# A change to a kernel

A Trainium2 kernel in raw Bass. Each change is traced through the code before it is run; then its result is given, and at the end why.

## The inputs

From the reference program:

~~~python
kernel_name = 'mk_gps_d1_gnn_r8_7016b1'
~~~

The reference program's inputs, by name, type and shape:

~~~text
x: float32 [6250, 256]
src: int32 [200000]
dst: int32 [200000]
L0_gnn_mask_embed: float32 [256]
L0_gnn_Wl: float32 [3, 256, 256]
L0_gnn_Wr: float32 [3, 256, 256]
L0_gnn_b: float32 [3, 256]
L0_gnn_gamma: float32 [3, 256]
L0_gnn_beta: float32 [3, 256]
L0_gnn_rmean: float32 [3, 256]
L0_gnn_rvar: float32 [3, 256]
L0_mix_wq: float32 [256, 256]
L0_mix_wk: float32 [256, 256]
L0_mix_wv: float32 [256, 256]
L0_mix_wo: float32 [256, 256]
L0_mix_bo: float32 [256]
L0_mix_ln_k_g: float32 [64]
L0_mix_ln_k_b: float32 [64]
L0_mix_ln_v_g: float32 [64]
L0_mix_ln_v_b: float32 [64]
L0_ffn_gate_w: float32 [256, 16]
L0_ffn_gate_b: float32 [16]
L0_ffn_w1: float32 [16, 256, 512]
L0_ffn_b1: float32 [16, 512]
L0_ffn_w2: float32 [16, 512, 256]
L0_ffn_b2: float32 [16, 256]
L0_ffn_gamma: float32 [256]
L0_ffn_beta: float32 [256]
~~~

## The kernel

This version passes the check below. Parts that the changes do not touch are left out, as marked.

~~~python
from contextlib import ExitStack, contextmanager
import concourse.bass as bass
from concourse import mybir
F32, F32R, BF16 = mybir.dt.float32, mybir.dt.float32r, mybir.dt.bfloat16
I32 = mybir.dt.int32
U32 = mybir.dt.uint32
ALU = mybir.AluOpType
ACT = mybir.ActivationFunctionType
X_AXIS = mybir.AxisListType.X
P = 128
N, D, EDGES, LAYERS = 6250, 256, 200000, 3
HALVES = D // P
# ... lines 13 to 20 left out
GROUP = 8
QUADS = 4
ECHUNKS = -(-EDGES // P)
ITERS = -(-ECHUNKS // (GROUP * QUADS))
# ... lines 25 to 31 stand in the diff
BATCHES = 12
SLOTS = 4
HEADS, HEAD = 4, 64
E, FF = 16, 512
# ... lines 36 to 41 left out
    def sem(name):
        taken.append(nc.alloc_semaphore(name))
        return taken[-1]
# ... lines 45 to 49 left out
        self.eng, self.sem, self.base, self.k, self.at = eng, sem, 0, 0, 0
# ... lines 51 to 59 left out
class Count:
# ... lines 61 to 64 left out
    def value(self, times=1, over=1):
# ... lines 66 to 71 left out
def after(eng, sem, count, times=1, over=1):
    v = count.value(times, over)
# ... lines 74 to 84 left out
class StepCount:
    def __init__(self, eng, sem, per, first):
        self.eng, self.sem, self.per, self.first = eng, sem, per, first
    def begin(self, t):
        self.at, self.k = (t + -self.first).value(times=self.per), 0
# ... lines 90 to 95 left out
    def finish(self):
        if self.k < self.per:
            self.eng.sem_inc(self.sem, self.per - self.k)
def rows(ap):
    return ap[0:FULL * P, :].rearrange("(t p) w -> p t w", p=P)
def index_stage(nc, mem, src, dst):
    with ExitStack() as ctx:
        sb = lambda n, s, d: ctx.enter_context(nc.sbuf_tensor(n, s, d))
        sem = ctx.enter_context(stage_semaphores(nc))
        s_sb, d_sb = sb("src_rows", [P, ETILES, P], I32), sb("dst_rows", [P, ETILES, P], I32)
# ... lines 106 to 111 stand in the diff
        rrows, rcols = rest // P, rest % P
        with nc.Block() as block:
            @block.sync
            def _(sp):
                sp.dma_start(mem.cf[:], mem.cf_dram).then_inc(const_in, 16)
                sp.dma_start(mem.ci[:], mem.ci_dram).then_inc(const_in, 16)
                sp.wait_ge(cleared, 2)
                for t, a in ((s_sb, src), (d_sb, dst)):
                    sp.dma_start(t[:, 0:full, :], a[0:full * P * P].rearrange("(i q p) -> q i p", q=P, p=P)).then_inc(loaded, 16)
                    sp.dma_start(t[0:rrows, full, :], a[full * P * P:full * P * P + rrows * P].rearrange("(q p) -> q p", p=P)).then_inc(loaded, 16)
                    sp.dma_start(t[rrows:rrows + 1, full, 0:rcols], a[EDGES - rcols:EDGES].rearrange("(q p) -> q p", q=1)).then_inc(loaded, 16)
                sp.wait_ge(moved, 1)
                for k in range(4):
                    m = FULL // 4
                    sp.dma_start(mem.xk[:, k * m:(k + 1) * m, :], rows(mem.x)[:, k * m:(k + 1) * m, :]).then_inc(x_in, 16)
                sp.dma_start(mem.xk[0:TAIL, FULL, :], mem.x[FULL * P:N, :]).then_inc(x_in, 16)
# ... lines 128 to 133 stand in the diff
            def _(pool):
                nc.gpsimd.memset(mem.zeros[:], 0.0)
                nc.gpsimd.memset(mem.minus_half[:], -0.5)
                nc.gpsimd.memset(mem.xk[:, FULL, :], 0.0).then_inc(moved, 1)
            @block.vector
            def _(dve):
                step = Steps(dve, own)
                nc.vector.memset(s_sb[:, full, :], 0).then_inc(cleared, 1)
# ... lines 142 to 147 stand in the diff
                step(nc.vector.tensor_scalar(s_sb[:], s_sb[:], P - 1, TILE_BITS + COL_BITS, ALU.bitwise_and, ALU.logical_shift_left))
                step(nc.vector.tensor_tensor(a2[:], a2[:], a3[:], ALU.bitwise_or))
                step(nc.vector.tensor_tensor(a2[:], a2[:], d_sb[:], ALU.bitwise_or))
                step(nc.vector.tensor_tensor(s_sb[:], s_sb[:], a2[:], ALU.bitwise_or))
                step(nc.vector.tensor_tensor(s_sb[:, full, :], s_sb[:, full, :], mem.pad_and, ALU.bitwise_and))
                nc.vector.tensor_tensor(s_sb[:, full, :], s_sb[:, full, :], mem.pad_or, ALU.bitwise_or).then_inc(cells_ready, 1)
                for i in range(ETILES):
                    if i % 4 == 0:
# ... lines 156 to 163 stand in the diff
                    if i % 4 == 3 or i == ETILES - 1:
                        last.then_inc(flipped, 1)
def mix_stage(nc, mem, w):
    with ExitStack() as ctx:
        sb = lambda n, s, d: ctx.enter_context(nc.sbuf_tensor(n, s, d))
        sem = ctx.enter_context(stage_semaphores(nc))
        bank, h, xk, ident = mem.bank, mem.h, mem.xk, mem.ident
# ... lines 171 to 199 left out
        with nc.Block() as block:
            @block.sync
            def _(sp):
# ... lines 203 to 206 left out
                for b in range(P // HEAD):
                    for k, n in enumerate(("ln_v_g", "ln_v_b")):
# ... lines 209 to 212 left out
            def _(pe):
# ... lines 214 to 233 left out
                def add(u):
                    tail = u.n is None and u.c == FULL
                    r, j = TAIL if tail else P, u.slot(2)
                    after(pe, kvn_ready, u + 1)
                    for a in range(HALVES):
                        nc.tensor.matmul(bank[7][:, a * V:a * V + P + 1], kvn[0:r, j, HALVES + a, 0:P], kvn[0:r, j, a, :],
                                         start=False, stop=tail, skip_group_check=True)
                        last = nc.tensor.matmul(bank[7][:, K_COL + a:K_COL + a + 1], kvn[0:r, j, a, 0:P], kvn[0:r, j, a, P:P + 1],
                                                start=False, stop=tail, skip_group_check=True)
                    last.then_inc(kv_added, 1)
                pe.wait_ge(zero_kv, 3)
                def step(t):
                    if (t + 2).exists(TILES):
                        flip(t + 2)
                    if (t + 1).exists(TILES):
                        product(t + 1)
                    if (t + -2).exists(TILES):
                        add(t + -2)
                first_pass(pe, step)
                pe.wait_ge(k_sum_ready, 1)
                for a in range(HALVES):
                    last = nc.tensor.matmul(bank[2][:, a * P:(a + 1) * P], k_sum[:, a, :], ident, start=True, stop=True)
# ... lines 256 to 266 left out
                def flip_again(u):
                    after(pe, xs2, u + 1)
                    after(pe, xt2, u + -1)
                    for a in range(HALVES):
                        last = nc.tensor.transpose(bank[3 + u.slot(2)][:, a * P:(a + 1) * P], xs[:, u.slot(4), a * P:(a + 1) * P], ident)
# ... lines 272 to 280 left out
                def step(t):
                    if (t + 1).exists(TILES):
                        flip_again(t + 1)
                    if t.exists(TILES):
                        mix(t)
                second_pass(pe, step)
            @block.scalar
            def _(act):
                act.wait_ge(w_in, 64)
                act.wait_ge(b_in, 16 * B_LOADS)
                for c in range(CHUNKS):
                    dest = mem.counts[c * CELL_CHUNK:(c + 1) * CELL_CHUNK].rearrange("(p s) -> p s", p=P)
                    act.dma_start(dest[:, 0:TILES * CHUNK].rearrange("p (r m) -> p r m", r=7),
                                  mem.zeros[:].rearrange("p (r m) -> p r m", r=1).to_broadcast([P, 7, 7 * CHUNK])).then_inc(mem.counts_zeroed, 16)
# ... lines 295 to 301 stand in the diff
                def flip_out(u):
                    after(act, xs_flipped, u + 1)
                    after(act, kv_ps, u + -1)
# ... lines 305 to 309 left out
                def step(t):
                    if (t + 2).exists(TILES):
                        flip_out(t + 2)
                        keep(t + 2)
                    if (t + 1).exists(TILES):
                        square(t + 1)
# ... lines 316 to 318 left out
                def again(u):
                    after(act, fl2, u + -3)
                    nc.scalar.copy(xs[:, u.slot(4), :], h[:, u.value(), :]).then_inc(xs2, 1)
# ... lines 322 to 325 left out
                def step(t):
                    if (t + 2).exists(TILES):
                        again(t + 2)
                    if (t + 1).exists(TILES):
                        out(t + 1)
# ... lines 331 to 338 left out
                def step(t):
                    if t.exists(TILES):
                        after(pool, head_var, t + 1)
                        power(nc, mem, hs[:, t.slot(4), :], 2 * HEADS).then_inc(head_rstd, 1)
                first_pass(pool, step)
            @block.vector
            def _(dve):
# ... lines 346 to 362 left out
                def normalise(u):
# ... lines 364 to 366 left out
                    nc.vector.tensor_scalar(xs[:, u.slot(4), :], xk[:, t, :], mean[:, bass.ds(t, 1)], rstd[:, bass.ds(t, 1)], ALU.subtract, ALU.mult).then_inc(xs_ready, 1)
                def scale(u):
# ... lines 369 to 372 left out
                    nc.vector.tensor_tensor(kvn[:, u.slot(2), :, 0:P].rearrange("p b (h d) -> p b h d", d=HEAD),
                                            blocks(kv_bank[u.slot(4)][:, :]), factor, ALU.mult).then_inc(kvn_ready, 1)
                def step(t):
                    own_step.begin(t)
                    if (t + 3).exists(TILES):
                        normalise(t + 3)
                    v = hs[:, t.slot(4), :]
                    if t.exists(TILES):
                        after(dve, sq_ready, t + 1)
                        own_step.issue(nc.vector.tensor_reduce(v, sq[:, t.slot(2), :].rearrange("p (g d) -> p g d", d=HEAD), X_AXIS, ALU.add))
                    if (t + -1).exists(TILES):
                        scale(t + -1)
                    if t.exists(TILES):
                        dve.wait_ge(own_tiles, own_step.at + own_step.k)
                        nc.vector.tensor_scalar(v, v, 1.0 / HEAD, EPS, ALU.mult, ALU.add).then_inc(head_var, 1)
                    own_step.finish()
# ... lines 389 to 404 left out
                for r, a in blocks:
                    last = nc.vector.scalar_tensor_tensor(out=kvb[r, a, r], in0=k_shift[r, :], scalar=v_part[r, a:a + 1], in1=kvb[r, a, r], op0=ALU.mult, op1=ALU.add)
# ... lines 407 to 410 left out
                nc.vector.tensor_scalar(kvb[:], kvb[:], 1.0 / N, None, ALU.mult).then_inc(kvb_ready, 1)
# ... lines 412 to 419 left out
                def step(t):
                    if t.exists(TILES):
                        after(dve, mixed, t + 1)
                        x = xk[:, t.value(), :]
                        nc.vector.tensor_tensor(x, bank[5 + t.slot(2)][:, 0:D], x, ALU.add).then_inc(mix_read, 1)
                second_pass(dve, step)
def ln_rows(nc, dve, step, stats, mean, rstd, tmp, var_ready, rstd_ready, width=D):
# ... lines 427 to 429 left out
    step(nc.vector.tensor_scalar(mean[:], mean[:], 0.5, None, ALU.mult))
    step(nc.vector.tensor_tensor(tmp[:], tmp[:], tmp[:], ALU.mult))
    step(nc.vector.tensor_tensor(rstd[:], v_e, v_o, ALU.add))
    step(nc.vector.tensor_scalar(tmp[:], tmp[:], 0.25, EPS, ALU.mult, ALU.add))
    nc.vector.scalar_tensor_tensor(out=rstd[:], in0=rstd[:], scalar=1.0 / width, in1=tmp[:], op0=ALU.mult, op1=ALU.add).then_inc(var_ready, 1)
# ... lines 435 to 437 left out
def scatter_stage(nc, mem):
    with ExitStack() as ctx:
        sb = lambda n, s, d: ctx.enter_context(nc.sbuf_tensor(n, s, d))
        sem = ctx.enter_context(stage_semaphores(nc))
        bank = mem.bank
        key_rows, key_bits = sb("key_rows", [P, GROUP * P], I32), sb("key_bits", [P, GROUP * P], BF16)
        masked = sb("key_masked", [P, GROUP * P], I32)
        dup_f, dup_in = sb("dup_mask_f", [P, GROUP * P], F32), sem("dup_mask_in")
        dup_mask = sb("dup_mask", [P, GROUP * P], BF16)
        equal = sb("equal", [P, 4, GROUP * P], BF16)
        value = sb("cell_value", [P, QUADS, GROUP], F32)
        earlier, is_dup = sb("earlier", [P, QUADS, GROUP], F32), sb("is_dup", [P, QUADS, GROUP], I32)
        cell = sb("cell_slot", [P, QUADS, GROUP], I32)
        lane, tile_no, bits_a, bits_b = (sb(n, [P, ETILES * P], F32 if n[:1] == "d" else I32) for n in ("dst_lane", "dst_tile", "bits_a", "bits_b"))
        iota = sb("iota_f", [P, P], F32)
        hot_lane, hot_tile = sb("hot_lane", [P, QUADS, GROUP, P], BF16), sb("hot_tile", [P, QUADS, GROUP, TILES], BF16)
        bias15 = sb("bias15", [P, 1], F32)
        keys_in, bits_ready, own, cleared = sem("keys_in"), sem("bits_ready"), sem("scatter_own"), sem("hot_cleared")
# ... lines 456 to 462 stand in the diff
        with nc.Block() as block:
            @block.sync
            def _(sp):
                rows4 = mem.cells_dram[0:ITERS * GQ * P].rearrange("(n q m) -> n q m", q=QUADS, m=GROUP * P)
                sp.dma_start(dup_f[:], mem.dup_mask_dram).then_inc(dup_in, 16)
                sp.dma_start(rows(mem.xm_dram), mem.xk[:, 0:FULL, :]).then_inc(xm_out, 16)
                sp.dma_start(mem.xm_dram[FULL * P:N, :], mem.xk[0:TAIL, FULL, :]).then_inc(xm_out, 16)
                sp.dma_start(mem.h[0:1, 0, :], mem.mask_embed.rearrange("(o d) -> o d", o=1)).then_inc(xm_out, 16)
                slots = mem.slot_rows.rearrange("(p t) d -> p (t d)", p=P)
                whole = XT * D // (7 * CHUNK)
                sp.dma_start(slots[:, 0:whole * 7 * CHUNK].rearrange("p (r m) -> p r m", r=whole),
                             mem.zeros[:].rearrange("p (r m) -> p r m", r=1).to_broadcast([P, whole, 7 * CHUNK])).then_inc(xm_out, 16)
                sp.dma_start(slots[:, whole * 7 * CHUNK:], mem.zeros[:, 0:XT * D - whole * 7 * CHUNK]).then_inc(xm_out, 16)
                with sp.Fori(0, ITERS) as n:
                    sp.wait_ge(masked_done, n + CREDIT)
                    for q in range(QUADS):
                        sp.dma_start(key_rows[32 * q:32 * q + 32, :], rows4[n][q].partition_broadcast(32)).then_inc(keys_in, 16)
                sp.wait_ge(xm_out, 16 * 5)
# ... lines 481 to 495 stand in the diff
                pe.sem_inc(hots_used, CREDIT)
                pe.wait_ge(cleared, 5)
                nc.tensor.matmul(deg_ps, hot_lane[:, 2, 0, :], hot_tile[:, 2, 0, :], start=True, stop=False, skip_group_check=True)
                def degrees(q):
                    for i in range(GROUP):
                        last = nc.tensor.matmul(deg_ps, hot_lane[:, q, i, :], hot_tile[:, q, i, :], start=False, stop=False, skip_group_check=True)
                    last.then_inc(hots_used, 1)
                with pe.Fori(0, ITERS) as n:
                    pe.wait_ge(bits_ready, n + 1)
                    for q in range(QUADS):
                        for i in range(GROUP):
                            k = GROUP * q + i
# ... lines 508 to 513 left out
                        pe.wait_ge(hots, QUADS * n + q + 1)
                        degrees((q + 2) % QUADS)
                pe.wait_ge(hots, QUADS * ITERS + 1)
                degrees(2)
                pe.wait_ge(hots, QUADS * ITERS + 2)
                degrees(3)
                nc.tensor.matmul(deg_ps, hot_lane[:, 3, 0, :], mem.zero_bf[:, 0:TILES], start=False, stop=True, skip_group_check=True).then_inc(deg_done, 1)
            @block.scalar
            def _(act):
                act.sem_inc(equals, 2)
                act.wait_ge(cleared, 5)
                with act.Fori(0, ITERS) as n:
                    for q in range(QUADS):
                        act.wait_ge(retired, QUADS * n + q + 1)
                        for i in range(GROUP):
                            k = GROUP * q + i
                            act.wait_ge(dots, GQ * n + k + 1 + CREDIT)
                            act.wait_ge(dups, GQ * n + k + 1)
                            nc.scalar.activation(equal[:, k % 4, :], pair(k), ACT.Relu, bias=bias15[:], scale=2.0,
                                                 accum_out=value[:, q, i:i + 1]).then_inc(equals, 1)
            @block.vector
# ... lines 535 to 541 stand in the diff
                nc.vector.memset(hot_tile[:, 2:4], 0.0).then_inc(cleared, 1)
                nc.vector.memset(mem.zero_bf[:], 0.0).then_inc(cleared, 1)
                nc.vector.memset(bias15[:], -15.0).then_inc(cleared, 1)
# ... lines 545 to 554 left out
                with dve.Fori(0, ITERS) as n:
                    step.loop(n, QUADS)
                    dve.wait_ge(keys_in, 64 * n + 64)
                    nc.vector.tensor_tensor(masked[:], key_rows[:], mem.bit_mask.to_broadcast([P, GROUP * P]), ALU.bitwise_and).then_inc(masked_done, 1)
                    dve.wait_ge(masked_done, n + 1 + CREDIT)
                    dve.wait_ge(dots, GQ * n + CREDIT)
                    nc.vector.tensor_scalar(key_bits[:], masked[:], 0.0, 0.5, ALU.not_equal, ALU.subtract).then_inc(bits_ready, 1)
                    for q in range(QUADS):
                        for i in range(GROUP):
                            k = GROUP * q + i
                            dve.wait_ge(equals, GQ * n + k + 3)
                            nc.vector.scalar_tensor_tensor(out=equal[:, k % 4, 0:(i + 1) * P], in0=equal[:, k % 4, 0:(i + 1) * P], scalar=1.0,
                                                           in1=dup_mask[:, (GROUP - 1 - i) * P:], op0=ALU.mult, op1=ALU.mult,
                                                           accum_out=earlier[:, q, i:i + 1]).then_inc(dups, 1)
                        cols = bass.ds(n * GQ + q * GROUP, GROUP)
                        dve.wait_ge(hots_used, QUADS * n + q + CREDIT)
                        flat = lambda t, m: t[:, cols].rearrange("p (g o) -> p g o", o=1).to_broadcast([P, GROUP, m])
                        row = lambda m: iota[:, 0:m].rearrange("p (o j) -> p o j", o=1).to_broadcast([P, GROUP, m])
                        nc.vector.tensor_tensor(hot_lane[:, q], flat(lane, P), row(P), ALU.is_equal)
                        nc.vector.tensor_tensor(hot_tile[:, q], flat(tile_no, TILES), row(TILES), ALU.is_equal).then_inc(hots, 1)
                        dve.wait_ge(dups, GQ * n + GROUP * q + GROUP + 4)
                        dve.wait_ge(retired, QUADS * n + q + 1)
# ... lines 577 to 583 stand in the diff
                step(nc.vector.reduce_max(mem.top[:, 0:1], mem.rdeg[:], X_AXIS))
                nc.vector.reciprocal(mem.rdeg[:], mem.rdeg[:])
def largest_degree(nc, mem):
    with ExitStack() as ctx:
        flipped, topped = (ctx.enter_context(nc.semaphore(n)) for n in ("top_flipped", "topped"))
        with nc.Block() as block:
            @block.tensor
            def _(pe):
                nc.tensor.transpose(mem.bank[0][0:1, 0:P], mem.top[:, 0:1], mem.ident).then_inc(flipped, 1)
            @block.vector
            def _(dve):
                dve.wait_ge(flipped, 1)
                nc.vector.reduce_max(mem.top[0:1, 1:2], mem.bank[0][0:1, 0:P], X_AXIS).then_inc(topped, 1)
                dve.wait_ge(topped, 1)
                nc.vector.tensor_copy(mem.top_int[0:1, 0:1], mem.top[0:1, 1:2])
def gnn_layer(nc, mem, layer, g):
    with ExitStack() as ctx:
        sb = lambda n, s, d: ctx.enter_context(nc.sbuf_tensor(f"{n}_{layer}", s, d))
        new_sem = ctx.enter_context(stage_semaphores(nc))
        sem = lambda n: new_sem(f"{n}_{layer}")
        bank, h, hi, lo = mem.bank, mem.h, mem.h_hi, mem.h_lo
# ... lines 605 to 608 left out
        landed = [sem(f"counts_in{k}") for k in range(SLOTS)]
# ... lines 610 to 612 left out
        with nc.Block() as block:
            @block.sync
            def _(sp):
                def load(n, b):
                    s0, m = batch_tiles(b)
                    k = b % SLOTS
                    if isinstance(n, int) and n == CHUNKS:
                        cells = mem.counts[CHUNKS * CELL_CHUNK:(CHUNKS + 1) * CELL_CHUNK].rearrange("(p s j) -> p s j", p=P, j=CHUNK)[:, s0:s0 + m, 0:P]
                        dest = mem.slot[k][:, 0:m * P].rearrange("p (s j) -> p s j", j=P)
                    else:
                        cells = mem.counts[0:CHUNKS * CELL_CHUNK].rearrange("(n p s) -> n p s", n=CHUNKS, p=P)[n][:, s0 * CHUNK:(s0 + m) * CHUNK]
                        dest = mem.slot[k][:, 0:m * CHUNK]
                    sp.dma_start(dest.bitcast(F32), cells).then_inc(landed[k], 16)
# ... lines 626 to 629 left out
                for i, name in enumerate(("rvar", "gamma", "b", "rmean", "beta")):
# ... lines 631 to 643 left out
            def _(pe):
                pe.sem_inc(z_ps, CREDIT)
# ... lines 646 to 671 left out
                def chunk(n, width, ty):
                    tiles = width // P
                    pe.wait_ge(agg_out, HALVES * n + CREDIT)
                    for b in range(BATCHES):
                        s0, m = batch_tiles(b)
                        pe.wait_ge(split, (s0 + m - 1) // 7 + 1)
                        pe.wait_ge(landed[b % SLOTS], 16 * (BATCHES // SLOTS) * n + 16 * (b // SLOTS + 1))
# ... lines 679 to 728 left out
            def _(dve):
                step = Steps(dve, own)
                dve.sem_inc(z_read, 2)
                dve.sem_inc(agg_out, CREDIT)
# ... lines 733 to 752 left out
                def finish(n, i, t):
# ... lines 754 to 756 left out
                    nc.vector.scalar_tensor_tensor(out=z1, in0=z[:, D:2 * D], scalar=mem.rdeg[:, bass.ds(t, 1)], in1=z1,
                                                   op0=ALU.mult, op1=ALU.add).then_inc(z_read, 1)
# ... lines 759 to 771 left out
def router_stage(nc, mem, f):
    with ExitStack() as ctx:
        sb = lambda n, s, d: ctx.enter_context(nc.sbuf_tensor(n, s, d))
        sem = ctx.enter_context(stage_semaphores(nc))
        bank, h = mem.bank, mem.h
# ... lines 777 to 784 left out
        counts, counts_i, ends = sb("e_counts", [P, E], F32), sb("e_counts_i", [P, E], I32), sb("e_ends", [P, E], F32)
        room, w_e = xm[:].rearrange("p t d -> p (t d)"), E * 2 * TILES
        before, place, keep = (room[:, k * w_e:(k + 1) * w_e].rearrange("p (e m) -> p e m", e=E) for k in range(3))
# ... lines 788 to 795 left out
        with nc.Block() as block:
# ... lines 797 to 809 left out
            def _(pe):
                pe.sem_inc(flipped, CREDIT)
# ... lines 812 to 851 left out
            def _(dve):
                step = Steps(dve, own)
                dve.sem_inc(logit_read, CREDIT)
# ... lines 855 to 862 left out
                def normalise(j, n, t):
                    dve.wait_ge(flipped, 2 * n + CREDIT)
                    nc.vector.tensor_scalar(xs[:, j, :], h[:, t, :], mem.mean[:, bass.ds(t, 1)], mem.rstd[:, bass.ds(t, 1)], ALU.subtract, ALU.mult).then_inc(xs_ready, 1)
# ... lines 866 to 931 left out
def dispatch_stage(nc, mem, f):
    with ExitStack() as ctx:
        sb = lambda n, s, d: ctx.enter_context(nc.sbuf_tensor(n, s, d))
        sem = ctx.enter_context(stage_semaphores(nc))
        xs, where = sb("dispatch_rows", [P, 4, D], F32), sb("dispatch_slot", [P, 4, 2], I32)
        ready, turn = sem("dispatch_ready"), sem("dispatch_turn")
        sent = [sem(f"dispatch_sent{j}") for j in range(4)]
        with nc.Block() as block:
# ... lines 940 to 945 left out
            def _(dve):
                def prepare(u):
# ... lines 948 to 950 left out
                    nc.vector.tensor_copy(where[:, j, :], mem.slots[:, t, :]).then_inc(ready, 1)
                four_steps(dve, 0, FULL, 4, prepare)
            @block.gpsimd
            def _(pool):
                def send(u):
# ... lines 956 to 958 left out
                    pool.sem_inc(turn, 1)
                    for k in range(2):
                        pool.indirect_dma_start(out=mem.slot_rows, out_offset=bass.IndirectOffsetOnAxis(ap=where[0:r, j, k:k + 1], axis=0),
                                                in_=xs[0:r, j, :], in_offset=None).then_inc(sent[j], 16)
# ... lines 963 to 965 left out
def expert_stage(nc, mem):
    with ExitStack() as ctx:
        sb = lambda n, s, d: ctx.enter_context(nc.sbuf_tensor(n, s, d))
        sem = ctx.enter_context(stage_semaphores(nc))
        bank = mem.bank
# ... lines 971 to 985 left out
        with nc.Block() as block:
            @block.sync
            def _(sp):
                for j in range(4):
                    sp.dma_start(xs[:, j, :], load_v[j]).then_inc(x_in[j], 16)
                def step(t):
                    if (t + 6).exists(XT) and (t + 2).exists(XT):
                        after(sp, flipped, t + 3)
                        j = (t + 6).slot(4)
                        sp.dma_start(xs[:, j, :], load_v[(t + 6).value()]).then_inc(x_in[j], 16)
                    if (t + -1).exists(XT):
                        after(sp, y_ready, t)
                        j = (t + -1).slot(2)
                        sp.dma_start(store_v[(t + -1).value()], y[:, j, :]).then_inc(y_out[j], 16)
# ... lines 1000 to 1003 left out
            def _(pe):
                pe.wait_ge(mem.b1_in, 16)
                nc.tensor.transpose(bank[7][:, 0:E * FT], mem.b1_rows[:], mem.ident[0:E * FT, 0:E * FT]).then_inc(b1_flipped, 1)
# ... lines 1007 to 1039 left out
                def step(t):
                    if (t + 2).exists(XT):
                        rows_flip(t + 2)
                    if (t + 1).exists(XT):
                        first_product(t + 1)
                    if t.exists(XT):
                        hidden_flip(t)
                    if (t + -1).exists(XT):
                        second_product(t + -1)
# ... lines 1049 to 1067 left out
                def step(t):
                    if (t + 2).exists(XT):
                        rows_out(t + 2)
                    if t.exists(XT):
                        hidden_out(t)
                    if (t + -1).exists(XT):
                        result_out(t + -1)
# ... lines 1075 to 1091 left out
                def step(t):
                    if (t + 1).exists(XT):
                        hidden_keep(t + 1)
                    if t.exists(XT):
                        hidden_out(t)
                run(dve, step)
def combine_stage(nc, mem, f, out):
    with ExitStack() as ctx:
        sb = lambda n, s, d: ctx.enter_context(nc.sbuf_tensor(n, s, d))
        sem = ctx.enter_context(stage_semaphores(nc))
        bank, h = mem.bank, mem.h
        gamma, beta, b2 = sb("ffn_gamma", [P, D], F32), sb("ffn_beta", [P, D], F32), sb("ffn_b2", [E, D], F32)
        rows_in, where = sb("gathered", [P, 4, 2, D], F32), sb("gather_slot", [P, 4, 2], I32)
# ... lines 1105 to 1116 left out
        with nc.Block() as block:
            @block.sync
            def _(sp):
# ... lines 1120 to 1123 left out
                def step(t):
                    u = t + -1
                    if not u.exists(TILES):
                        return
                    after(sp, res_ready, u + 1)
                    if u.n is None and u.c == FULL:
                        sp.dma_start(out[FULL * P:N, :], res[0:TAIL, u.slot(4), :]).then_inc(stored[u.slot(4)], 16)
                    else:
                        sp.dma_start(out_v[u.value()], res[:, u.slot(4), :]).then_inc(stored[u.slot(4)], 16)
# ... lines 1133 to 1136 left out
            def _(pool):
                def gather(u):
# ... lines 1139 to 1141 left out
                    pool.sem_inc(turn, 1)
                    for k in range(2):
                        pool.indirect_dma_start(out=rows_in[0:r, j, k, :], out_offset=None, in_=mem.slot_out,
                                                in_offset=bass.IndirectOffsetOnAxis(ap=where[0:r, j, k:k + 1], axis=0)).then_inc(gathered[j], 16)
                def step(t):
                    if (t + 3).exists(TILES):
                        gather(t + 3)
                    if t.exists(TILES):
                        after(pool, var_ready, t + 1)
                        power(nc, mem, mv[:, t.slot(2), 1:2], 1).then_inc(rstd_ready, 1)
                run(pool, step)
            @block.tensor
            def _(pe):
                pe.wait_ge(in_b, 48)
                def flip(u):
                    after(pe, weigh_ready, u + 1)
                    after(pe, wT_ready, u + -1)
                    nc.tensor.transpose(bank[u.slot(2)][0:E, 0:P], wrow[:, u.slot(4), :], mem.ident).then_inc(w_flipped, 1)
# ... lines 1160 to 1163 left out
                def step(t):
                    if (t + 2).exists(TILES):
                        flip(t + 2)
                    if (t + 1).exists(TILES):
                        bias(t + 1)
                run(pe, step)
            @block.scalar
            def _(act):
                act.wait_ge(offset_ready, 1)
                def step(t):
                    u = t + 2
                    if not u.exists(TILES):
                        return
                    after(act, res_ready, u + -3)
                    nc.scalar.activation(acc[:, u.slot(4), :], h[:, u.value(), :], ACT.Identity, scale=mem.rstd[:, bass.ds(u.value(), 1)],
                                         bias=offset[:, bass.ds(u.value(), 1)]).then_inc(acc_set, 1)
                    after(act, w_flipped, u + 1)
                    after(act, bias_ps, u + -1)
                    nc.scalar.copy(wT[:, u.slot(2), :], bank[u.slot(2)][0:E, 0:P]).then_inc(wT_ready, 1)
                run(act, step)
            @block.vector
            def _(dve):
                nc.vector.scalar_tensor_tensor(out=offset[:], in0=mem.mean[:], scalar=-1.0, in1=mem.rstd[:], op0=ALU.mult, op1=ALU.mult).then_inc(offset_ready, 1)
                own_step = StepCount(dve, own, 7, FIRST)
                dve.wait_ge(in_b, 48)
                def ask(u):
# ... lines 1190 to 1192 left out
                    nc.vector.tensor_copy(where[:, u.slot(4), :], mem.slots[:, t, :]).then_inc(where_ready, 1)
                def step(t):
                    own_step.begin(t)
                    if (t + 3).exists(TILES):
                        ask(t + 3)
                    u, now, before = t + -1, t.exists(TILES), (t + -1).exists(TILES)
                    a, b, r = acc[:, t.slot(4), :], norm[:, u.slot(4), :], res[:, u.slot(4), :]
                    m, old = mv[:, t.slot(2), :], mv[:, u.slot(2), :]
                    def add(k):
                        return nc.vector.scalar_tensor_tensor(out=a, in0=rows_in[:, t.slot(4), k, :], scalar=mem.gates[:, k, bass.ds(t.value(), 1)],
                                                              in1=a, op0=ALU.mult, op1=ALU.add)
                    if now:
                        after(dve, acc_set, t + 1)
                        after(dve, gathered[t.slot(4)], t + 4, times=32, over=4)
                        own_step.issue(add(0))
                    if before:
                        after(dve, rstd_ready, u + 1)
                        own_step(nc.vector.tensor_scalar(b, acc[:, u.slot(4), :], old[:, 0:1], old[:, 1:2], ALU.subtract, ALU.mult))
                    if now:
                        if not before:
                            own_step.eng.wait_ge(own, own_step.at + own_step.k)
                        own_step.issue(add(1))
                    if before:
                        own_step(nc.vector.tensor_tensor(b, b, gamma[:], ALU.mult))
                    if now:
                        if not before:
                            own_step.eng.wait_ge(own, own_step.at + own_step.k)
                        after(dve, bias_ps, t + 1)
                        nc.vector.tensor_tensor(a, a, bank[2 + t.slot(2)][:, 0:D], ALU.add).then_inc(rows_done, 1)
                    if before:
                        own_step(nc.vector.tensor_tensor(b, b, beta[:], ALU.add))
                    if now:
                        after(dve, rows_done, t + 1)
                        own_step.issue(nc.vector.bn_stats(st[:, t.slot(2), :], a))
                    if before:
                        after(dve, stored[u.slot(4)], u, times=16, over=4)
                        nc.vector.tensor_tensor(r, b, h[:, u.value(), :], ALU.add).then_inc(res_ready, 1)
                    if now:
                        dve.wait_ge(own, own_step.at + own_step.k)
                        dve.sem_inc(aggr_turn, 1)
                        own_step(nc.vector.bn_aggr(m, st[:, t.slot(2), :]))
                        nc.vector.tensor_scalar(m[:, 1:2], m[:, 1:2], EPS, None, ALU.add).then_inc(var_ready, 1)
                    own_step.finish()
# ... lines 1236 to 1238 left out
def program(nc, a, out, stage=9):
    mem = Memory()
    with ExitStack() as ctx:
        sb = lambda n, s, d: ctx.enter_context(nc.sbuf_tensor(n, s, d))
        mem.psum = ctx.enter_context(nc.psum_tensor("psum", [P, 8 * 512], F32))
        mem.bank = [mem.psum[:, k * 512:(k + 1) * 512] for k in range(8)]
        mem.h = sb("h", [P, TILES, D], F32)
        mem.cf = sb("const_f", [P, 3 * P + 1], F32)
        mem.ident, mem.iota, mem.tri = (mem.cf[:, k * P:(k + 1) * P] for k in range(3))
        mem.minus_half = sb("minus_half", [P, 1], F32)
        mem.valid = mem.cf[:, 3 * P:3 * P + 1]
        mem.rdeg, mem.top, mem.top_int = sb("rdeg", [P, TILES], F32), sb("top", [P, 2], F32), sb("top_int", [P, 1], I32)
        mem.x, mem.mask_embed, mem.cf_dram, mem.ci_dram = a["x"], a["L0_gnn_mask_embed"], a["const_f"][:, 0:3 * P + 1], a["const_i"]
# ... lines 1252 to 1257 stand in the diff
        mem.counts_zeroed = ctx.enter_context(nc.semaphore("counts_zeroed"))
# ... lines 1259 to 1267 stand in the diff
            mem.dup_mask_dram = a["const_f"][:, 3 * P + 1:]
            index_stage(nc, mem, a["src"], a["dst"])
# ... lines 1270 to 1278 left out
        with ExitStack() as late:
# ... lines 1280 to 1283 left out
            mem.gates, mem.weigh, mem.slots = sbl("gates", [P, 2, TILES], F32), sbl("weigh", [P, TILES, E], F32), sbl("slots", [P, TILES, 2], I32)
            mem.tile_expert, mem.rank_i = sbl("tile_expert", [1, XT], I32), sbl("rank_i", [P, E], I32)
# ... lines 1286 to 1315 left out
def constants(np):
    p = np.arange(P)
    ident = np.eye(P, dtype=np.float32)
    iota = np.broadcast_to(p.astype(np.float32), (P, P))
    tri = (p[:, None] < p[None, :]).astype(np.float32)
# ... lines 1321 to 1331 stand in the diff
    import numpy as np
    import concourse.bacc as bacc
    from concourse.bass_utils import run_bass_kernel_spmd
    nc = bacc.Bacc("TRN2", target_bir_lowering=False, num_devices=1)
    arrays, a = {}, {}
    for name, value in list({k: inputs[k] for k in INPUTS}.items()) + list(constants(np).items()):
        value = np.ascontiguousarray(value)
        arrays[f"in_{name}"] = value
        a[name] = nc.dram_tensor(f"in_{name}", value.shape, mybir.dt.from_np(value.dtype), kind="ExternalInput").ap()
    out = nc.dram_tensor("out_rows", (N, D), F32, kind="ExternalOutput").ap()
    program(nc, a, out)
    return run_bass_kernel_spmd(nc, [arrays], core_ids=[0]).results[0]["out_rows"]
~~~

## The check

Each version is built for the chip and then run in the instruction-level simulator with its race detector on. The run must end, and the outputs must be finite and agree with the reference within bounds. A version can fail by a data race, a semaphore race, a deadlock, NaN or inf, wrong values, a read of memory that it has not written, or a refusal by the build. The simulator fills memory that was never written with NaN and refuses most reads of bytes that still belong to an earlier tile.

## Change 1, to the kernel above

~~~diff
--- before.py
+++ after.py
@@ -25,7 +25,9 @@
 ECOLS = ITERS * GROUP * QUADS
 ETILES = -(-ECOLS // P)
 DUMMY = (CHUNKS + 1) * CELL_CHUNK
-CELLS = DUMMY + 2 * GROUP * P
+DUMMY_PAD = DUMMY + QUADS * GROUP * P
+CELLS = DUMMY_PAD + GROUP * P
+LANDED = 16 * GROUP
 TAG = 0x20000000
 CREDIT = 1
 EXACT = 4096
@@ -106,6 +108,11 @@
         a2, a3 = sb("cell_tile", [P, ETILES, P], I32), sb("cell_chunk", [P, ETILES, P], I32)
         cleared, loaded, own, cells_ready = sem("edges_cleared"), sem("edges_loaded"), sem("index_own"), sem("cells_ready")
         stored, flipped, const_in = sem("cells_stored"), sem("cells_flipped"), sem("const_in")
+        ends = sb("chunk_ends", [P, 2, ETILES], F32)
+        per_tile = P // GROUP
+        top, low = sb("group_top", [ETILES, per_tile], F32), sb("group_low", [ETILES, per_tile], F32)
+        clash, clash_i = sb("group_clash", [ETILES, per_tile], F32), sb("group_clash_i", [ETILES, per_tile], I32)
+        ends_ready, ends_flipped, clash_ready, clash_out, clash_in = (sem(n) for n in ("ends_ready", "ends_flipped", "clash_ready", "clash_out", "clash_in"))
         x_in, moved, pool_set = sem("x_in"), sem("x_pad_set"), sem("pool_set")
         full = EDGES // (P * P)
         rest = EDGES - full * P * P
@@ -128,6 +135,11 @@
                 sp.wait_ge(cells_ready, 1)
                 store = mem.cells_dram.rearrange("(i q p) -> q i p", q=P, p=P)
                 sp.dma_start(store, s_sb[:]).then_inc(stored, 16)
+                sp.wait_ge(clash_ready, 1)
+                sp.dma_start(mem.waits_dram.rearrange("(i r) -> i r", r=per_tile), clash_i[:]).then_inc(clash_out, 16)
+                sp.wait_ge(clash_out, 16)
+                sp.dma_start(mem.landed_before[:], mem.waits_dram.rearrange("(o m) -> o m", o=1)).then_inc(clash_in, 16)
+                sp.wait_ge(clash_in, 16)
                 sp.wait_ge(stored, 16)
                 sp.wait_ge(x_in, 80)
             @block.gpsimd
@@ -142,6 +154,9 @@
                 nc.vector.memset(d_sb[:, full, :], 0).then_inc(cleared, 1)
                 dve.wait_ge(const_in, 32)
                 dve.wait_ge(loaded, 96)
+                nc.vector.tensor_reduce(ends[:, 0, :], d_sb[:], X_AXIS, ALU.max)
+                step(nc.vector.tensor_reduce(ends[:, 1, :], d_sb[:], X_AXIS, ALU.min))
+                dve.sem_inc(ends_ready, 1)
                 nc.vector.tensor_scalar(a2[:], s_sb[:], PART_BITS, COL_BITS, ALU.logical_shift_right, ALU.logical_shift_left)
                 nc.vector.tensor_scalar(a3[:], d_sb[:], COL_BITS, PART_BITS + TILE_BITS + COL_BITS, ALU.logical_shift_right, ALU.logical_shift_left)
                 nc.vector.tensor_scalar(d_sb[:], d_sb[:], CHUNK - 1, TAG, ALU.bitwise_and, ALU.bitwise_or)
@@ -156,8 +171,19 @@
                         dve.wait_ge(flipped, i // 4 + 1)
                     nc.vector.tensor_scalar(mem.cell_col[:, i * P:(i + 1) * P], mem.bank[i // 4][:, (i % 4) * P:(i % 4 + 1) * P].bitcast(I32),
                                             TAG, None, ALU.bitwise_xor)
+                dve.wait_ge(ends_flipped, 1)
+                chunks = lambda k: mem.bank[5][0:ETILES, k * P:(k + 1) * P].rearrange("i (r g) -> i r g", g=GROUP)
+                nc.vector.memset(clash[:], 1.0)
+                nc.vector.tensor_reduce(top[:], chunks(0), X_AXIS, ALU.max)
+                step(nc.vector.tensor_reduce(low[:], chunks(1)[:, :, 1:], X_AXIS, ALU.min))
+                step(nc.vector.tensor_tensor(clash[:, 1:], top[:, 0:per_tile - 1], low[:, 1:], ALU.is_ge))
+                nc.vector.tensor_scalar(clash_i[:], clash[:], float(LANDED - 1), 1.0, ALU.mult, ALU.add).then_inc(clash_ready, 1)
             @block.tensor
             def _(pe):
+                pe.wait_ge(ends_ready, 1)
+                for k in range(2):
+                    last = nc.tensor.transpose(mem.bank[5][0:ETILES, k * P:(k + 1) * P], ends[:, k, :], mem.ident)
+                last.then_inc(ends_flipped, 1)
                 pe.wait_ge(cells_ready, 1)
                 for i in range(ETILES):
                     last = nc.tensor.transpose(mem.bank[i // 4][:, (i % 4) * P:(i % 4 + 1) * P], s_sb[:, i, :].bitcast(F32), mem.ident)
@@ -295,7 +321,7 @@
                 dest = mem.counts[CHUNKS * CELL_CHUNK:(CHUNKS + 1) * CELL_CHUNK].rearrange("(p s j) -> p s j", p=P, j=CHUNK)
                 act.dma_start(dest[:, 0:28, 0:P], mem.zeros[:].rearrange("p (s j) -> p s j", j=P)).then_inc(mem.counts_zeroed, 16)
                 act.dma_start(dest[:, 28:TILES, 0:P], mem.zeros[:, 0:21 * P].rearrange("p (s j) -> p s j", j=P)).then_inc(mem.counts_zeroed, 16)
-                act.dma_start(mem.counts[DUMMY:DUMMY + 2 * GROUP * P].rearrange("(p s) -> p s", p=P), mem.zeros[:, 0:2 * GROUP]).then_inc(mem.counts_zeroed, 16)
+                act.dma_start(mem.counts[DUMMY:CELLS].rearrange("(p s) -> p s", p=P), mem.zeros[:, 0:(CELLS - DUMMY) // P]).then_inc(mem.counts_zeroed, 16)
                 def keep(u):
                     after(act, xs_ready, u + 1)
                     nc.scalar.copy(h[:, u.value(), :], xs[:, u.slot(4), :]).then_inc(act_h, 1)
@@ -456,7 +482,8 @@
         dots, equals, dups, cells_set, retired, hots, hots_used = (
             sem(n) for n in ("dots", "equals", "dups", "cells_set", "groups_retired", "hots", "hots_used"))
         own_turns, own_turns_pool = sem("own_turns"), sem("own_turns_pool")
-        scattered, deg_done, masked_done, xm_out = sem("scattered"), sem("deg_done"), sem("masked_done"), sem("xm_out")
+        deg_done, masked_done, xm_out = sem("deg_done"), sem("masked_done"), sem("xm_out")
+        scattered = [sem(f"scattered{q}") for q in range(QUADS)]
         GQ = GROUP * QUADS
         pair = lambda k: mem.psum[:, 2 * (k % 2) * 512:(2 * (k % 2) + 2) * 512]
         deg_ps = bank[4][:, 0:TILES]
@@ -481,15 +508,24 @@
             @block.gpsimd
             def _(pool):
                 pool.wait_ge(mem.counts_zeroed, 16 * (CHUNKS + 3))
+                def add(index, amount, landed):
+                    pool.indirect_dma_start(out=mem.counts_2d, out_offset=bass.IndirectOffsetOnAxis(ap=index, axis=0),
+                                            in_=amount, in_offset=None, compute_op=ALU.add).then_inc(landed, 16)
+                for i in range(GROUP):
+                    add(mem.dummy[:, i:i + 1], mem.zeros[:, 0:1], scattered[QUADS - 1])
                 with pool.Fori(0, ITERS) as n:
                     for q in range(QUADS):
+                        before = scattered[(q - 1) % QUADS]
                         pool.wait_ge(cells_set, QUADS * n + q + 1)
+                        landed = pool.value_load(mem.landed_before[0:1, bass.ds(QUADS * n + q, 1)], min_val=1, max_val=LANDED)
+                        pool.wait_ge(before, LANDED * n + landed)
                         pool.sem_inc(own_turns_pool, 1)
-                        for i in range(GROUP):
-                            pool.indirect_dma_start(out=mem.counts_2d, out_offset=bass.IndirectOffsetOnAxis(ap=cell[:, q, i:i + 1], axis=0),
-                                                    in_=value[:, q, i:i + 1], in_offset=None, compute_op=ALU.add).then_inc(scattered, 16)
-                        pool.wait_ge(scattered, 16 * GROUP * (QUADS * n + q + 1))
+                        for i in range(1, GROUP):
+                            add(cell[:, q, i:i + 1], value[:, q, i:i + 1], scattered[q])
+                        pool.wait_ge(before, LANDED * n + LANDED)
                         pool.sem_inc(retired, 1)
+                        add(cell[:, q, 0:1], value[:, q, 0:1], scattered[q])
+                pool.wait_ge(scattered[QUADS - 1], LANDED * (ITERS + 1))
             @block.tensor
             def _(pe):
                 pe.sem_inc(dots, CREDIT)
@@ -535,7 +571,7 @@
             def _(dve):
                 step = Steps(dve, own)
                 dve.sem_inc(dups, 4)
-                dve.sem_inc(retired, 4)
+                dve.sem_inc(retired, 3)
                 dve.sem_inc(masked_done, CREDIT)
                 dve.sem_inc(hots, 2)
                 nc.vector.memset(hot_lane[:, 2:4], 0.0).then_inc(cleared, 1)
@@ -577,7 +613,7 @@
                         nc.vector.tensor_copy(cell[:, q, :], cc[:, cols])
                         step(nc.vector.tensor_scalar(is_dup[:, q, :], earlier[:, q, :], 0.0, None, ALU.is_gt))
                         dve.sem_inc(own_turns, 1)
-                        nc.vector.copy_predicated(cell[:, q, :], is_dup[:, q, :], mem.dummy).then_inc(cells_set, 1)
+                        nc.vector.copy_predicated(cell[:, q, :], is_dup[:, q, :], mem.dummy[:, q * GROUP:(q + 1) * GROUP]).then_inc(cells_set, 1)
                 step.end(QUADS, ITERS)
                 dve.wait_ge(deg_done, 1)
                 step(nc.vector.tensor_scalar(mem.rdeg[:], deg_ps, 1.0, None, ALU.max))
@@ -1252,6 +1288,7 @@
         mem.counts_2d = nc.dram_tensor("counts", [CELLS, 1], F32).ap()
         mem.counts = mem.counts_2d.rearrange("n o -> (n o)")
         mem.cells_dram = nc.dram_tensor("cells", [ETILES * P * P], I32).ap()
+        mem.waits_dram = nc.dram_tensor("landed_before_rows", [ETILES * P // GROUP], I32).ap()
         mem.slot_rows = nc.dram_tensor("slot_rows", [XT * P, D], F32).ap()
         mem.slot_out = nc.dram_tensor("slot_out", [XT * P, D], F32).ap()
         mem.xm_dram = nc.dram_tensor("x_mix", [N, D], F32).ap()
@@ -1259,9 +1296,10 @@
         with ExitStack() as early:
             sbe = lambda n, s, d: early.enter_context(nc.sbuf_tensor(n, s, d))
             mem.xk = sbe("x_keep", [P, TILES, D], F32)
-            mem.ci = sbe("const_i", [P, 1 + GROUP + 2 * P], I32)
-            mem.bit_mask, mem.dummy = mem.ci[:, 0:1], mem.ci[:, 1:1 + GROUP]
-            mem.pad_and, mem.pad_or = (mem.ci[:, 1 + GROUP + k * P:1 + GROUP + (k + 1) * P] for k in range(2))
+            mem.ci = sbe("const_i", [P, 1 + QUADS * GROUP + 2 * P], I32)
+            mem.bit_mask, mem.dummy = mem.ci[:, 0:1], mem.ci[:, 1:1 + QUADS * GROUP]
+            mem.pad_and, mem.pad_or = (mem.ci[:, 1 + QUADS * GROUP + k * P:1 + QUADS * GROUP + (k + 1) * P] for k in range(2))
+            mem.landed_before = sbe("landed_before", [1, ETILES * P // GROUP], I32)
             mem.zeros = sbe("zeros", [P, 7 * CHUNK], F32)
             mem.zero_bf = sbe("zero_bf", [P, P], BF16)
             mem.cell_col = sbe("cell_col", [P, ETILES * P], I32)
@@ -1321,11 +1359,11 @@
     dup = np.concatenate([np.ones((P, (GROUP - 1) * P), np.float32), tri.T], axis=1)
     const_f = np.ascontiguousarray(np.concatenate([ident, iota, tri, (p < TAIL)[:, None], dup], axis=1), dtype=np.float32)
     bit = (np.uint32(1) << (p % 32).astype(np.uint32)).view(np.int32)[:, None]
-    dummy = DUMMY + np.arange(GROUP)[None, :] * P + p[:, None]
+    dummy = DUMMY + np.arange(QUADS * GROUP)[None, :] * P + p[:, None]
     edge = (ETILES - 1) * P * P + np.arange(P * P).reshape(P, P)
     pad = edge >= EDGES
     pad_and = np.where(pad, 0, -1)
-    pad_or = np.where(pad, (DUMMY + GROUP * P + (edge - EDGES) % (GROUP * P)) | TAG, 0)
+    pad_or = np.where(pad, (DUMMY_PAD + (edge - EDGES) % (GROUP * P)) | TAG, 0)
     const_i = np.ascontiguousarray(np.concatenate([bit, dummy, pad_and, pad_or], axis=1).astype(np.int32))
     return {"const_f": const_f, "const_i": const_i}
 def kernel(**inputs):
~~~

### Trace

1. The diff in order.
 - Constants: `DUMMY_PAD`, larger `CELLS`, `LANDED = 16 * GROUP` = 128.
 - Index stage: `ends`, `top`, `low`, `clash`, `clash_i`, five semaphores; SP stores `clash_i` to `waits_dram` and loads `landed_before`; DVE reduces `d_sb`; PE transposes into bank 5.
 - Mix stage: the zeroing of the counts tail is widened.
 - Scatter stage: `scattered` becomes four semaphores; Pool's loop is rewritten; `retired` credit goes from 4 to 3; the dummy slice is per quad.
 - Program and constants: `waits_dram`, `const_i` layout, `landed_before`, `dummy`, `pad_or`.

2. Sizes. ECHUNKS = 1563, ITERS = 49, ECOLS = 1568, ETILES = 13, per_tile = 16. `landed_before` holds 208 words; the loop reads index 4n+q, at most 4*48+3 = 195. `clash_i` [13,16] fills 208 words in (i r) order. Chunk number is 128i+row, so group number is 16i+r, which matches 4n+q. The index agrees.

3. Are `ends` inputs written? `d_sb` is loaded, its last tile is memset, and DVE has waited `loaded` 96. The second reduce goes through `step`, then `ends_ready` is raised. The body of `Steps` is left out; its use before `copy_predicated` is consistent with an increment and a wait. The later overwrite of `d_sb` follows on the same engine after that wait. Indices below 6250 are exact in fp32.

4. PE. `ident` comes with `const_in` 32, which DVE waited for before raising `ends_ready`. Transposes of [128,13] fp32 give [13,128] in bank 5, columns 0-127 and 128-255. The edge transposes use banks 0 to 3 (12//4 = 3), so DVE's reads of bank 5 meet no PE write there; `ends_flipped` orders them. Each DVE reduce has one PSUM input, which the Trainium skill's PSUM page permits.

5. Clash arithmetic. `top` and `low` are [13,16]; `low` takes chunks 1 to 7. `clash[:, 1:]` is top[r-1] >= low[r]; column 0 stays 1.0. The `step` on `low` finishes the memset too. `clash_i` is 1*127+1 = 128 or 0*127+1 = 1. SP waits `clash_ready`, stores, waits 16, loads, waits 16. The DRAM read after write is ordered by completion, as the skill's DMA page requires.

6. Tail memory. CELLS - DUMMY = 32*128 + 8*128 = 5120, 40 words per partition, and `zeros[:, 0:40]` matches. The DMA count stays CHUNKS+3. Pads are edges 200000 to 200703 within the loop, all in group 195, so (edge-EDGES)%1024 gives 704 distinct cells. Their dst is 0, so group 195 is marked as a clash. `const_i` is 1+32+256 wide on both sides.

7. Scatter count by hand. Eight zero adds bring `scattered[3]` to 128. n=0,q=0: before = scattered[3]; `landed_before[0]` is 128; the wait is 128 and passes when all landed. Adds 1..7 are issued, the second wait is 128, `retired` rises, add 0 brings scattered[0] towards 128. q=1: before = scattered[0], final wait 128. n=1,q=0: scattered[3] is 256, and the wait is 128+128. n=48,q=3: waits scattered[2] at 6144+128 = 6272. The end waits scattered[3] at 128*50 = 6400, matching 8 initial plus 49*8 adds. No deadlock in these counts.

8. Is the reuse of `cell[:, q]` and `value[:, q]` safe with credit 3? Group G waits `retired` G+1, so G-2 Pool increments, the last made in turn G-3. That turn waited for group G-4 in full, the prior owner of the slot. G=3 needs 4 = 3+1, from turn 0, which depends on nothing later. The change from 4 to 3 exactly pays for the moved increment. DVE's credit precedes Pool's first increment through `cells_set`.

9. Can concurrent adds hit one cell? With landed = 1, adds 1..7 of group G can overlap group G-1. The test top[G-1] < low[G] separates destinations. Chunk 0 is not in `low`, but add 0 follows the full wait. Group G-2 is complete before add 0 of G-1, hence before turn G. Duplicates go to dummy columns 8q+i, distinct for neighbouring quads. The initial adds share quad 0's dummies, but turn 0 waits for 128. The skill's DMA page says an accumulate beside another access of the same bytes loses data; no same bytes meet here, if the cell code is injective, and the printed bit fields suggest it is.

10. Is `wait_ge(before, LANDED * n + landed)` with landed = 1 sound? Seven adds, then the eighth, post on one semaphore, so the threshold 128n+1 can be met by any of them. The skill's DMA page says an intermediate value does not tell which bytes have landed. Does anything consume that knowledge? Adds 1..7 touch cells disjoint from all of G-1, and the full wait follows before `retired` and add 0. So no data depends on which increment came. It is nevertheless a partial wait over several DMAs, which a strict semaphore detector may report. It arises only where dst makes groups disjoint; the input order is not printed. This remains open.

11. The register read: `value_load` on Pool has bounds 1..128 and the values are 1 or 128; index-stage data has landed before that stage ends. SBUF grows by about 1 KiB per partition, small.

12. Forecast. Data, counts, slots and bounds all close. The riskiest new access is the overlapped accumulate into `counts_2d`, closed by the `is_ge` test together with the full wait before add 0. The remaining danger is the partial threshold of step 10 being reported as a semaphore race. A pass is the likelier result, with that reservation.

Verdict before the run: it passes the check (chance of passing: 62 in 100).

### Result

The version failed with a semaphore race.

~~~text
SemaphoreRace: Pool (I-1448) waits for semaphore $119 scattered1 >= 129, which can be met by Pool (I-1405) (incremented it to 144) and also by Pool (I-1428) (incremented it to 256): on hardware the wait may pass after either.
~~~

## Trying a fix

Step 10 found it: with `landed` 1 at n=1, q=2, `scattered1 >= 129` counts part of group 5, whose eight adds (144 to 256) are unordered. The floor must be 0: 128n is already proven. Groups 0 to 3 keep the full wait, so no threshold is zero.

~~~diff
--- before.py
+++ after.py
@@ -178,5 +178,6 @@
                 step(nc.vector.tensor_reduce(low[:], chunks(1)[:, :, 1:], X_AXIS, ALU.min))
                 step(nc.vector.tensor_tensor(clash[:, 1:], top[:, 0:per_tile - 1], low[:, 1:], ALU.is_ge))
-                nc.vector.tensor_scalar(clash_i[:], clash[:], float(LANDED - 1), 1.0, ALU.mult, ALU.add).then_inc(clash_ready, 1)
+                step(nc.vector.memset(clash[0:1, 0:QUADS], 1.0))
+                nc.vector.tensor_scalar(clash_i[:], clash[:], float(LANDED), None, ALU.mult).then_inc(clash_ready, 1)
             @block.tensor
             def _(pe):
@@ -518,5 +519,5 @@
                         before = scattered[(q - 1) % QUADS]
                         pool.wait_ge(cells_set, QUADS * n + q + 1)
-                        landed = pool.value_load(mem.landed_before[0:1, bass.ds(QUADS * n + q, 1)], min_val=1, max_val=LANDED)
+                        landed = pool.value_load(mem.landed_before[0:1, bass.ds(QUADS * n + q, 1)], min_val=0, max_val=LANDED)
                         pool.wait_ge(before, LANDED * n + landed)
                         pool.sem_inc(own_turns_pool, 1)
~~~

A disjoint group now waits for 128n, which the full wait one round earlier already proved; the next adds on that semaphore are issued after it, so they are ordered after every counted increment. Clashing groups still wait for 128n + 128. New risks are small: the lower register bound of 0, and one more `step`. An overlap of adds in `counts_2d` that the first fault hid could still show, though the destination test keeps the cells apart. Chance of passing: 82 in 100.

The patched version passed the check.

The pass confirms that the partial threshold was the only fault the check met; the patched version was not run on a chip. The patch cures it: the remaining thresholds are already proven or full. It gives up any overlap of groups 1 to 3, which the added memset forces to the full wait; that is more order than the data of any disjoint group among them needs. No run tested the memset alone. No other printed wait takes a loaded count.

## Why change 1 failed

A wait may leave an increment uncounted if that increment comes after the wait, or after every increment the wait counted; this is how the check treats waits for at least a count. Before the change one `scattered` semaphore was waited for in full, `16 * GROUP * (QUADS * n + q + 1)`, before the next group's adds were issued, so no threshold cut through a group.

On a chip, likely only the checker objects. The DMA page of the Trainium skill says an intermediate value shows nothing about which bytes landed, but the printed code draws no such conclusion: adds 1 to 7 go to cells disjoint from the previous group, and the full wait precedes `retired` and add 0. No chip run exists.

The trace in hindsight. Step 10 reached the exact place, `wait_ge(before, LANDED * n + landed)` with landed = 1, and said the threshold "can be met by any of them". It then asked whether data depended on the choice. That was the wrong test: the check asks whether each increment that the wait does not count is ordered after the wait or after the increments that it counts. Step 12 thus ranked a near-certain report below a pass.

Step 7 ran the counts only with the full value. Running n=1, q=2 with 1 shows the fault on paper: the threshold lies one above a settled 128, with eight increments of 16 pending. Step 10 left the matter to the unprinted edge order, yet the change has a purpose only if some groups are disjoint, and each such group, outside those that column 0 of `clash` marks anyway, takes this wait. The patched version keeps the same adds in the same order, and its pass agrees with the data arguments of steps 8 and 9, which hold under recount.

To carry over. When a change makes a DMA wait optional through a loaded threshold, check that the "no wait" value is no higher than a count already waited for in full. One unit above that count, with several unordered DMAs pending on the semaphore, is a semaphore race for this check even if no data depends on it.
